# A change to a kernel

A Trainium2 kernel in raw Bass. Each change is traced through the code before it is run; then its result is given, and at the end why.

## The kernel

This version passes the check below. Parts that the changes do not touch are left out, as marked.

~~~python
from contextlib import ExitStack
import concourse.bass as bass
from concourse import mybir
F32 = mybir.dt.float32
BF16 = mybir.dt.bfloat16
I16 = mybir.dt.int16
ALU = mybir.AluOpType
ACT = mybir.ActivationFunctionType
AX = mybir.AxisListType
P = 128
B, S, H = 4, 256, 256
SC = 1601
IC = H // P
NT = B * S // P
TB = S // P
D = 128
G = 8
HPG = 2
NQ = TB * HPG
KT = (SC + P - 1) // P
TAIL = SC - (KT - 1) * P
NGB = G * B
WCOLS = 2 * HPG * D + 4 * D
CQ, CQX, CK, CV, CKX = 0, 256, 512, 640, 768
STAGE = 2 * IC * SC + 4 * IC * S
FF, NE = 128, 8
EH = NE // 2
NH1, D1 = 32, 8
HQ, R = NH1 // 4, 4 * D1
VC = 16
NBITS = 4
# ... lines 32 to 34 left out
ROUND_INT = 1.5 * 2.0 ** 23
NCH = 2 * G * HPG
WIDE = 8 * H
THREE = ((0, 0), (0, 1), (1, 0))
COLS = ["ln_w", "ln_b", "s_q", "s_qx", "s_k", "s_v"]
DCOLS = ["qln_w", "qln_b", "qxln_w", "qxln_b", "kln_w", "kln_b", "kxln_w", "kxln_b"]
SCAL = ["wq", "wqx", "wk", "wv", "pw", "pin", "gx0", "gx1", "gf0", "gf1", "scale", "bscale"]
KINDS = (("q", "wq", CQ, 256), ("qx", "wqx", CQX, 256), ("k", "wk", CK, 128), ("v", "wv", CV, 128))
SEMS = """
pe_end act_end dve_end pool_end sp_end
x_in const_in w_in0 w_in1 ctx_in0 ctx_in1 w_out0 w_out1 ctx_out0 ctx_out1 xq_out0 xq_out1 row_out
ident_zero ident_done mhalf_done rsm_made gate_tanh consts_ready
ln_stats ln_aggr ln_eps ln_rs ln_out xw_turned xw_done
w_hi w_lo_dve w_lo_pool ctx_hi ctx_lo_dve ctx_lo_pool
xq_scaled xq_clip xq_exp xq_mag xq_add xq_done
ld0 ld1 rsm_in0 rsm_in1
pa_full kn_full v_hi v_lo st_done mv_done rs_eps rs_pow nm_raw nm_done normed tk_full k_hi k_t32 k_lo
bank_full mx_part negmax exp_x exp_s tp_full p_hi p_lo tv_done sum_read pv_free clipped y_exp y_mag y_add yq_done
ty_full ty_done fill_done
wp_in0 wp_in1 wp_hi wp_lo proj_done proj_added
fw_in fw_tanh fw_coef fw_step fw_bias
ffn_in ln2_turned ln2_hi ln2_lo ln2_x32 gate_full gate_exp rank_done route_step
up_full f_tanh f_mid f_act f_gate f_turned g_hi g_lo down_full f_added
l1w_in l1w_hi l1w_lo l1_zero l1_eps6 l1_ld0 l1_ld1
xst_done xmv_done xrs_eps xrs_done xn_done xt_full xT_hi xT_lo
l1_pa l1_kn l1_sq l1_ss l1_rr0 l1_rr l1_sqrt l1_rec l1_v l1_hd l1_s0 stack_up stk_full qk_done
l1_s l1_exp l1_pv l1_os l1_ot l1_den l1_att l1_x
last_full last_mul last_add out_done
""".split()
class Mem:
    pass
def beside(j):
    return j % 3 == 1
def tb_turns():
    order = [("k", c) for c in range(10)]
    def step(it, n):
        if it < NGB and n % 2 and n // 2 >= 2:
            order.append(("k", 10 * it + n // 2 - 2))
    for n in range(4 * NGB):
        it, q = n // 4, n % 4
        last = n - 1
        for g in range(2):
            if last >= 0:
                order.append(("p", 4 * last + g))
        step(it + 1, 6 * q)
        step(it + 1, 6 * q + 1)
        step(it + 1, 6 * q + 2)
        for g in range(2, 4):
            if last >= 0:
                order.append(("p", 4 * last + g))
        step(it + 1, 6 * q + 3)
        step(it + 1, 6 * q + 4)
        if q == 1 and it:
            order.append(("y", it - 1))
        step(it + 1, 6 * q + 5)
    order += [("p", 4 * (4 * NGB - 1) + g) for g in range(4)] + [("y", NGB - 1)]
    turns = {}
    for i, user in enumerate(order):
        turns[user] = (i % 2, order[i - 2] if i >= 2 else None)
    return turns
TB_TURN = tb_turns()
def stage_begin(e, s, n):
    e.wait_ge(s["pe_end"], n)
    e.wait_ge(s["act_end"], n)
    e.wait_ge(s["dve_end"], n)
    e.wait_ge(s["pool_end"], n)
    e.wait_ge(s["sp_end"], n)
def build(nc, A, out):
    m = Mem()
    whole = ExitStack()
    with whole:
        s = {n: whole.enter_context(nc.semaphore(n)) for n in SEMS}
        m.A, m.out = A, out
        m.w_split = nc.dram_tensor("w_split", (G, P, 2 * IC * WCOLS), BF16, kind="Internal").ap()
        m.stage_d = nc.dram_tensor("stage_d", (B, P, STAGE), BF16, kind="Internal").ap()
        m.rsm_d = nc.dram_tensor("rsm_d", (P, 2 * G * HPG), F32, kind="Internal").ap()
# ... lines 111 to 117 left out
def allocate(nc, m, whole):
    def sb(ctx, name, shape, dt):
        return ctx.enter_context(nc.sbuf_tensor(name, shape, dt))
    def ps(name, shape, dt):
        return whole.enter_context(nc.psum_tensor(name, shape, dt))
    m.x = sb(whole, "x", [P, NT, H], F32)
    m.ident = sb(whole, "ident", [P, P], F32)
    m.identb = sb(whole, "identb", [P, P], BF16)
    m.mhalf = sb(whole, "mhalf", [P, 64], F32)
    m.cols = sb(whole, "cols", [P, len(COLS) * IC], F32)
# ... lines 128 to 135 left out
    m.score = ps("score", [P, 4 * 512], F32)
    m.tb = [ps("tb0", [P, 512], F32), ps("tb1", [P, 512], F32)]
    m.pv = ps("pv", [P, 512], F32)
    m.pa = ps("pa", [P, 512], F32)
    with ExitStack() as attn:
        m.catq = sb(attn, "catq", [P, NGB * 2 * NQ * P], BF16)
        with ExitStack() as c:
            m.smc = sb(c, "smc", [P, 2 * G * HPG], F32)
# ... lines 144 to 156 left out
        with ExitStack() as c:
            m.rsm = [sb(c, f"rsm{i}", [P, 2 * HPG * D], F32) for i in range(2)]
            m.stage = [sb(c, f"stage{i}", [P, STAGE], BF16) for i in range(2)]
            m.wsb = [sb(c, f"wsb{i}", [P, 2, IC, WCOLS], BF16) for i in range(2)]
            m.QT = [sb(c, f"QT{i}", [P, 2, 2, NQ * P], BF16) for i in range(2)]
            m.KS = [sb(c, f"KS{i}", [P, 2, S], BF16) for i in range(2)]
            m.VS = [sb(c, f"VS{i}", [P, 2, TB, D], BF16) for i in range(2)]
            m.KX = [sb(c, f"KX{i}", [P, 2, SC], BF16) for i in range(2)]
            m.VX = [sb(c, f"VX{i}", [P, 2, KT, D], BF16) for i in range(2)]
            m.P32 = [sb(c, f"P32_{i}", [P, SC + S], F32) for i in range(2)]
            m.PT = [sb(c, f"PT{i}", [P, 2, 512], BF16) for i in range(2)]
            m.kn = [sb(c, f"kn{i}", [P, 512], F32) for i in range(3)]
            m.t32 = [sb(c, f"t32_{i}", [P, 512], F32) for i in range(2)]
            m.ast = [sb(c, f"a_st{i}", [P, 4, 6], F32) for i in range(3)]
            m.amv = [sb(c, f"a_mv{i}", [P, 4, 2], F32) for i in range(3)]
            m.ars = [sb(c, f"a_rs{i}", [P, 4], F32) for i in range(3)]
            m.anm = [sb(c, f"a_nm{i}", [P, 4], F32) for i in range(3)]
            m.mxp = [sb(c, f"mxp{i}", [P, 2], F32) for i in range(2)]
            m.nmx = [sb(c, f"nmx{i}", [P, 2], F32) for i in range(2)]
            m.sums = [sb(c, f"sums{i}", [P, 2], F32) for i in range(2)]
            m.rsum = [sb(c, f"rsum{i}", [P, 2], F32) for i in range(2)]
            m.yq = sb(c, "yq", [P, 2, NQ, P], BF16)
            m.ye = sb(c, "ye", [P, 2, P], BF16)
            m.ym = sb(c, "ym", [P, 2, P], F32)
            m.yt = sb(c, "yt", [P, 2, P], F32)
        with ExitStack() as c:
            m.raw = [sb(c, f"raw{i}", [P, WIDE], F32) for i in range(2)]
            m.wp = sb(c, "wp", [P, 2, NCH * H], BF16)
            m.w13 = sb(c, "w13", [P, 2, 2, IC, NE * FF], BF16)
            m.w2 = sb(c, "w2", [P, 2, NE, H], BF16)
            m.b_pb = sb(c, "b_pb", [P, H, NBITS], F32)
            m.b_nb = sb(c, "b_nb", [P, H, NBITS], F32)
            m.b_bits = sb(c, "b_bits", [P, 3, NBITS], F32)
            m.b_w32 = sb(c, "b_w32", [P, IC, H], F32)
            m.b_coef = sb(c, "b_coef", [P, NBITS], F32)
            m.wg = sb(c, "wg", [P, IC, NE], F32)
            m.brow = sb(c, "brow", [P, NE], F32)
            m.f_xn = sb(c, "f_xn", [P, NT, H], F32)
            m.f_xT = sb(c, "f_xT", [P, 2, IC, NT * P], BF16)
            m.f_x32 = sb(c, "f_x32", [P, IC, NT * P], F32)
# ... lines 197 to 226 left out
def col(m, n, ic):
    at = COLS.index(n) * IC + ic
    return m.cols[:, at:at + 1]
def dcol(m, n):
    return m.dcols[:, DCOLS.index(n):DCOLS.index(n) + 1]
def sc(m, n):
    return m.scal[:, SCAL.index(n):SCAL.index(n) + 1]
def flat(t):
    return t.rearrange("p a b -> p (a b)")
def sp_prologue(e, m, s):
    A = m.A
# ... lines 238 to 242 left out
    def load_weights(g):
        p = g % 2
        if g >= 2:
            e.wait_ge(s["w_hi"], 10 * (g - 1))
            e.wait_ge(s["w_lo_dve"], 8 * (g - 1))
            e.wait_ge(s["w_lo_pool"], 2 * (g - 1))
        e.dma_start(m.wf[p][:, :, :], A["w_all"][g]).then_inc(s[f"w_in{p}"], 16)
    def load_context(c):
        p, b, ic = c % 2, c // IC, c % IC
        if c >= 2:
            e.wait_ge(s["ctx_lo_dve"], c - 1)
            e.wait_ge(s["ctx_lo_pool"], c - 1)
        e.dma_start(m.cf[p][:, :], A["ctxT"][:, ic, b, :]).then_inc(s[f"ctx_in{p}"], 16)
# ... lines 256 to 290 left out
def pool_layernorm(e, m, s, k, eps):
    e.wait_ge(s["ln_aggr"], k + 1)
    e.tensor_scalar(m.rs[:, :], m.mv[:, :, 1], eps, None, ALU.add).then_inc(s["ln_eps"], 1)
    e.wait_ge(s["ln_eps"], k + 1)
    e.tensor_tensor(m.rs[:, :], m.rs[:, :], m.mhalf[:, 0:NT], ALU.pow).then_inc(s["ln_rs"], 1)
# ... lines 296 to 329 left out
def dve_prologue(e, m, s):
    e.wait_ge(s["ident_done"], 1)
    e.tensor_copy(m.identb[:, :], m.ident[:, :])
    e.wait_ge(s["const_in"], 64)
    e.reciprocal(m.rsmc[:, :], m.smc[:, :]).then_inc(s["rsm_made"], 1)
    e.wait_ge(s["gate_tanh"], 1)
    e.tensor_scalar(m.gate[:, 0:1], m.gate[:, 0:1], sc(m, "pw"), sc(m, "pin"), ALU.mult, ALU.mult)
    for n in range(4):
        e.tensor_scalar(m.dcols[:, n:n + 1], m.dcols[:, n:n + 1], float(D) ** -0.5, None, ALU.mult)
    for n, (kind, ws, _, _) in enumerate(KINDS):
        at = COLS.index("s_" + kind) * IC
        e.tensor_scalar(m.win[:, n * IC:(n + 1) * IC], m.cols[:, at:at + IC], sc(m, ws), None, ALU.mult)
    e.reciprocal(m.rin[:, :], m.cols[:, 2 * IC:6 * IC]).then_inc(s["consts_ready"], 1)
    e.wait_ge(s["x_in"], 16)
# ... lines 344 to 346 left out
    for ic in range(IC):
        for q in range(2):
            bank = 2 * ic + q
            e.wait_ge(s["xw_turned"], bank + 1)
            e.tensor_scalar(m.xw[:, ic, q * 512:(q + 1) * 512], m.score[:, bank * 512:(bank + 1) * 512],
                            col(m, "ln_w", ic), col(m, "ln_b", ic), ALU.mult, ALU.add).then_inc(s["xw_done"], 1)
    for g in range(G):
# ... lines 354 to 364 left out
        if g % 2 == 1:
# ... lines 366 to 369 left out
            e.wait_ge(s["xq_clip"], n + 1)
            e.tensor_scalar(m.ex[:, :, :].bitcast(I16), y[:, :, :].bitcast(I16), 0x7F80, None,
                            ALU.bitwise_and).then_inc(s["xq_exp"], 1)
            e.wait_ge(s["xq_exp"], n + 1)
# ... lines 374 to 378 left out
            e.tensor_tensor(y[:, :, :], m.y32[:, :, :], m.mag[:, :, :], ALU.subtract).then_inc(s["xq_done"], 1)
    for t in m.tb:
        e.memset(t[:, :], 0.0)
    e.drain().then_inc(s["dve_end"], 1)
# ... lines 383 to 410 left out
def pe_prologue(e, m, s):
    e.wait_ge(s["ident_done"], 1)
    e.wait_ge(s["ln_out"], 2)
    for ic in range(IC):
        for q in range(2):
            bank = 2 * ic + q
            for t in range(4):
                at = bank * 512 + t * P
                i = e.transpose(m.score[:, at:at + P], m.xn[:, 4 * q + t, ic * P:(ic + 1) * P], m.ident[:, :])
            i.then_inc(s["xw_turned"], 1)
    e.drain().then_inc(s["pe_end"], 1)
def ctx_op(m, p, part, ic, a, b):
    o = (part * IC + ic) * SC
    return m.stage[p][:, o + a:o + b]
def xq_op(m, p, kind, ic, a, b):
    o = 2 * IC * SC + (kind * IC + ic) * S
    return m.stage[p][:, o + a:o + b]
def chunk_shape(j):
    if j < 2:
        return 4, D, P
    if j == 2:
        return 2, D, P
    k2 = min(2, KT - 2 * (j - 3))
    return k2, 2 * D, (P if k2 == 2 else TAIL)
def chunk_dst(m, it, j, part):
    p = it % 2
    if j < 2:
        return m.QT[p][:, j, part, :]
    if j == 2:
        return m.KS[p][:, part, :]
    blocks, _, rows = chunk_shape(j)
    at = 2 * (j - 3) * P
    return m.KX[p][:, part, at:at + (blocks - 1) * P + rows]
def chunk_norm(j):
    return "qln" if j == 0 else "qxln" if j == 1 else "kln" if j == 2 else "kxln"
def value_src_dst(m, c, part):
    it, j = c // 10, c % 10
    p, b = it % 2, c % 3
    if j == 2:
        return m.kn[b][:, 256:512].rearrange("p (s d) -> p s d", s=2), m.VS[p][:, part, :, :]
    k2, _, rows = chunk_shape(j)
    c0 = 2 * (j - 3)
    src = m.kn[b][0:rows, 0:k2 * 256].rearrange("p (s c) -> p s c", s=k2)[:, :, D:2 * D]
    return src, m.VX[p][0:rows, part, c0:c0 + k2, :]
def wait_tb(e, s, turn):
    _, before = TB_TURN[turn]
    if before is None:
        return
    kind, n = before
    if kind == "p":
        e.wait_ge(s["p_lo"], n + 1)
    elif kind == "y":
        e.wait_ge(s["ty_done"], n + 1)
    elif beside(n % 10 + 2):
        e.wait_ge(s["k_t32"], 3 * (n // 10) + (n % 10 - 2) // 3 + 1)
    else:
        e.wait_ge(s["k_hi"], n + 1)
def sp_attention(e, m, s):
    stage_begin(e, s, 1)
    def load(it):
        p, g, b = it % 2, it // B, it % B
        if it >= 2:
            e.wait_ge(s["pa_full"], 10 * (it - 1))
        e.dma_start(m.stage[p][:, :], m.stage_d[b]).then_inc(s[f"ld{p}"], 16)
        e.dma_start(m.wsb[p][:, :, :, :].rearrange("p a b c -> p (a b c)"), m.w_split[g]).then_inc(s[f"ld{p}"], 16)
    def load_rsm(it):
        p, g = it % 2, it // B
        if it >= 2:
            e.wait_ge(s["pv_free"], 4 * (it - 1))
        e.dma_start(m.rsm[p][:, :], m.rsm_d.rearrange("(g c) f -> g (c f)", g=G)[g:g + 1, :].partition_broadcast(
            P)).then_inc(s[f"rsm_in{p}"], 16)
    load(0)
    load(1)
    load_rsm(0)
    load_rsm(1)
    load(2)
    for it in range(1, NGB):
        if it + 2 < NGB:
            load(it + 2)
        if it + 1 < NGB and it >= 1:
            load_rsm(it + 1) if it + 1 >= 2 else None
    e.sem_inc(s["sp_end"], 1)
def pool_attention(e, m, s):
    stage_begin(e, s, 1)
    def step(it, n):
        if it >= NGB or n % 2 == 0:
            return
        j = n // 2
        if j < 10:
            c = 10 * it + j
            b = c % 3
            blocks, _, rows = chunk_shape(j)
            if j >= 2:
                v = 8 * it + j - 2
                src, lo = value_src_dst(m, c, 1)
                _, hi = value_src_dst(m, c, 0)
                e.wait_ge(s["v_hi"], v + 1)
                e.tensor_tensor(lo, src, hi, ALU.subtract).then_inc(s["v_lo"], 1)
            rs, nm = m.ars[b][0:rows, 0:blocks], m.anm[b][0:rows, 0:blocks]
            e.wait_ge(s["mv_done"], c + 1)
            e.tensor_scalar(rs, m.amv[b][0:rows, 0:blocks, 1], EPS5, None, ALU.add).then_inc(s["rs_eps"], 1)
            e.wait_ge(s["rs_eps"], c + 1)
            e.tensor_tensor(rs, rs, m.mhalf[0:rows, 0:blocks], ALU.pow).then_inc(s["rs_pow"], 1)
            e.wait_ge(s["rs_pow"], c + 1)
            e.tensor_tensor(nm, m.amv[b][0:rows, 0:blocks, 0], rs, ALU.mult).then_inc(s["nm_raw"], 1)
            e.wait_ge(s["nm_raw"], c + 1)
            e.tensor_scalar(nm, nm, -1.0, None, ALU.mult).then_inc(s["nm_done"], 1)
        if j >= 2:
            c = 10 * it + j - 2
            blocks, _, rows = chunk_shape(j - 2)
            width = (blocks - 1) * P + rows
            if beside(j):
                e.wait_ge(s["k_t32"], 3 * it + (j - 4) // 3 + 1)
            else:
                e.wait_ge(s["k_hi"], c + 1)
            e.tensor_tensor(chunk_dst(m, it, j - 2, 1), m.t32[c % 2][:, 0:width], chunk_dst(m, it, j - 2, 0),
                            ALU.subtract).then_inc(s["k_lo"], 1)
    def quantise(n):
        y = m.yq[:, :, n % NQ, :]
        e.wait_ge(s["y_exp"], n + 1)
        e.tensor_scalar(m.ym[:, :, :], m.ye[:, :, :], 2.0 ** -6, ROUND_F8, ALU.max, ALU.mult).then_inc(s["y_mag"], 1)
        e.wait_ge(s["y_mag"], n + 1)
        e.tensor_tensor(m.yt[:, :, :], y, m.ym[:, :, :], ALU.add).then_inc(s["y_add"], 1)
        e.wait_ge(s["y_add"], n + 1)
        e.tensor_tensor(y, m.yt[:, :, :], m.ym[:, :, :], ALU.subtract).then_inc(s["yq_done"], 1)
    for n in range(24):
        step(0, n)
    for n in range(4 * NGB):
        it, q = n // 4, n % 4
        for r in range(6):
            step(it + 1, 6 * q + r)
        if n:
            quantise(n - 1)
    quantise(4 * NGB - 1)
    e.drain().then_inc(s["pool_end"], 1)
def dve_attention(e, m, s):
    stage_begin(e, s, 1)
    def step(it, n):
        if it >= NGB or n % 2 == 0:
            return
        j, p = n // 2, it % 2
        if j < 10:
            c = 10 * it + j
            b = c % 3
            blocks, stride, rows = chunk_shape(j)
            if beside(j):
                width = 512 if j < 3 else 256 * blocks
                e.wait_ge(s["pa_full"], c + 1)
                if c >= 3:
                    e.wait_ge(s["tk_full"], c - 2)
                    e.wait_ge(s["v_lo"], values_before(c - 2))
                e.tensor_copy(m.kn[b][0:rows, 0:width], m.pa[0:rows, 0:width]).then_inc(s["kn_full"], 1)
            e.wait_ge(s["kn_full"], c + 1)
            if j >= 2:
                src, hi = value_src_dst(m, c, 0)
                if it >= 2:
                    e.wait_ge(s["tv_done"], 16 * (it - 1))
                e.tensor_copy(hi, src).then_inc(s["v_hi"], 1)
            for i in range(blocks - 1):
                e.bn_stats(m.ast[b][0:rows, i, :], m.kn[b][0:rows, i * stride:i * stride + D])
            i = blocks - 1
            e.bn_stats(m.ast[b][0:rows, i, :], m.kn[b][0:rows, i * stride:i * stride + D]).then_inc(s["st_done"], 1)
            e.wait_ge(s["st_done"], c + 1)
            for i in range(blocks - 1):
                e.bn_aggr(m.amv[b][0:rows, i, :], m.ast[b][0:rows, i, :])
            i = blocks - 1
            e.bn_aggr(m.amv[b][0:rows, i, :], m.ast[b][0:rows, i, :]).then_inc(s["mv_done"], 1)
        if j >= 2 and beside(j):
            c = 10 * it + j - 2
            blocks, _, rows = chunk_shape(j - 2)
            width = (blocks - 1) * P + rows
            w = chunk_norm(j - 2)
            e.wait_ge(s["k_hi"], c + 1)
            if c >= 2:
                e.wait_ge(s["k_lo"], c - 1)
            e.tensor_scalar(m.t32[c % 2][:, 0:width], m.tb[TB_TURN["k", c][0]][:, 0:width], dcol(m, w + "_w"),
                            dcol(m, w + "_b"), ALU.mult, ALU.add).then_inc(s["k_t32"], 1)
    def p_lo(n, g):
        bank, pt = m.tb[TB_TURN["p", 4 * n + g][0]], m.PT[g % 2]
        w = len(GROUPS[g]) * P
        e.wait_ge(s["p_hi"], 4 * n + g + 1)
        e.tensor_tensor(pt[:, 1, 0:w], bank[:, 0:w], pt[:, 0, 0:w], ALU.subtract).then_inc(s["p_lo"], 1)
    def finish(n):
        it, q, par = n // 4, n % 4, n % 2
        p, h = it % 2, q % HPG
        e.wait_ge(s["exp_s"], n + 1)
        e.reciprocal(m.rsum[par][:, :], m.sums[par][:, :]).then_inc(s["sum_read"], 1)
        e.wait_ge(s["sum_read"], n + 1)
        e.wait_ge(s["tv_done"], 4 * n + 4)
        e.wait_ge(s[f"rsm_in{p}"], 16 * (it // 2 + 1))
        if it:
            e.wait_ge(s["ty_full"], it)
        e.scalar_tensor_tensor(m.yq[:, 0, q, :], m.pv[:, 0:P], m.rsum[par][:, 0:1], m.rsm[p][:, h * D:(h + 1) * D],
                               ALU.mult, ALU.mult)
        e.scalar_tensor_tensor(m.yq[:, 1, q, :], m.pv[:, P:2 * P], m.rsum[par][:, 1:2],
                               m.rsm[p][:, (HPG + h) * D:(HPG + h + 1) * D], ALU.mult,
                               ALU.mult).then_inc(s["pv_free"], 1)
        e.wait_ge(s["pv_free"], n + 1)
        y = m.yq[:, :, q, :]
        e.tensor_scalar(y, y, FP8_MAX, -FP8_MAX, ALU.min, ALU.max).then_inc(s["clipped"], 1)
    def quantise(n):
        e.wait_ge(s["clipped"], n + 1)
        if n:
            e.wait_ge(s["yq_done"], n)
        e.tensor_scalar(m.ye[:, :, :].bitcast(I16), m.yq[:, :, n % NQ, :].bitcast(I16), 0x7F80, None,
                        ALU.bitwise_and).then_inc(s["y_exp"], 1)
    def turn_y(it):
        e.wait_ge(s["ty_full"], it + 1)
        e.tensor_copy(m.catq[:, it * 2 * NQ * P:(it + 1) * 2 * NQ * P],
                      m.tb[TB_TURN["y", it][0]][:, :].bitcast(BF16)).then_inc(s["ty_done"], 1)
    for n in range(24):
        step(0, n)
    for n in range(4 * NGB):
        it, q, par = n // 4, n % 4, n % 2
        if n:
            p_lo(n - 1, 0)
            p_lo(n - 1, 1)
        step(it + 1, 6 * q)
        e.wait_ge(s["bank_full"], 4 * n + 2)
        e.tensor_reduce(m.mxp[par][:, 0:1], m.score[:, 0:SPLITX], AX.X, ALU.max)
        step(it + 1, 6 * q + 1)
        step(it + 1, 6 * q + 2)
        e.wait_ge(s["bank_full"], 4 * n + 4)
        if n >= 2:
            e.wait_ge(s["exp_s"], n - 1)
        e.tensor_reduce(m.nmx[par][:, 1:2], m.score[:, SELF0:SELF0 + S], AX.X, ALU.max, negate=True)
        e.tensor_reduce(m.mxp[par][:, 1:2], m.score[:, SPLITX:SC], AX.X, ALU.max).then_inc(s["mx_part"], 1)
        e.wait_ge(s["mx_part"], n + 1)
        e.tensor_reduce(m.nmx[par][:, 0:1], m.mxp[par][:, :], AX.X, ALU.max, negate=True).then_inc(s["negmax"], 1)
        if n:
            p_lo(n - 1, 2)
            p_lo(n - 1, 3)
        step(it + 1, 6 * q + 3)
        step(it + 1, 6 * q + 4)
        if q == 1 and it:
            turn_y(it - 1)
        if n:
            finish(n - 1)
        step(it + 1, 6 * q + 5)
        if n:
            quantise(n - 1)
    n = 4 * NGB - 1
    for g in range(4):
        p_lo(n, g)
    finish(n)
    quantise(n)
    turn_y(NGB - 1)
    e.drain().then_inc(s["dve_end"], 1)
def values_before(c):
    return 8 * (c // 10) + max(0, c % 10 - 2)
def act_attention(e, m, s):
    stage_begin(e, s, 1)
    def step(it, n):
        if it >= NGB:
            return
        j, p = n // 2, it % 2
        if n % 2 == 0:
            if j >= 2:
                c = 10 * it + j - 2
                b = c % 3
                blocks, stride, rows = chunk_shape(j - 2)
                e.wait_ge(s["nm_done"], c + 1)
                for i in range(blocks):
                    row = m.kn[b][0:rows, i * stride:i * stride + D]
                    a = e.activation(row, row, ACT.Identity, bias=m.anm[b][0:rows, i:i + 1],
                                     scale=m.ars[b][0:rows, i:i + 1])
                a.then_inc(s["normed"], 1)
            return
        if j < 10 and not beside(j):
            c = 10 * it + j
            b = c % 3
            blocks, _, rows = chunk_shape(j)
            width = 512 if j < 3 else 256 * blocks
            e.wait_ge(s["pa_full"], c + 1)
            if c >= 3:
                e.wait_ge(s["tk_full"], c - 2)
                e.wait_ge(s["v_lo"], values_before(c - 2))
            e.copy(m.kn[b][0:rows, 0:width], m.pa[0:rows, 0:width]).then_inc(s["kn_full"], 1)
        if j >= 2:
            c = 10 * it + j - 2
            blocks, _, rows = chunk_shape(j - 2)
            width = (blocks - 1) * P + rows
            w = chunk_norm(j - 2)
            bank = m.tb[TB_TURN["k", c][0]][:, 0:width]
            e.wait_ge(s["tk_full"], c + 1)
            if not beside(j):
                if c >= 2:
                    e.wait_ge(s["k_lo"], c - 1)
                e.activation(m.t32[c % 2][:, 0:width], bank, ACT.Identity, scale=dcol(m, w + "_w"),
                             bias=dcol(m, w + "_b"))
            if it >= 2:
                e.wait_ge(s["bank_full"], 16 * (it - 1))
            e.activation(chunk_dst(m, it, j - 2, 0), bank, ACT.Identity, scale=dcol(m, w + "_w"),
                         bias=dcol(m, w + "_b")).then_inc(s["k_hi"], 1)
    def p_hi(n, g):
        w = len(GROUPS[g]) * P
        e.wait_ge(s["tp_full"], 4 * n + g + 1)
        if 4 * n + g >= 2:
            e.wait_ge(s["tv_done"], 4 * n + g - 1)
        e.copy(m.PT[g % 2][:, 0, 0:w], m.tb[TB_TURN["p", 4 * n + g][0]][:, 0:w]).then_inc(s["p_hi"], 1)
    for n in range(24):
        step(0, n)
    for n in range(4 * NGB):
        it, q, par = n // 4, n % 4, n % 2
        if n:
            p_hi(n - 1, 0)
# ... lines 717 to 724 left out
        if n >= 2:
            e.wait_ge(s["tp_full"], 4 * (n - 1))
            e.wait_ge(s["sum_read"], n - 1)
        e.activation(m.P32[par][:, 0:SC], m.score[:, 0:SC], ACT.Exp, bias=m.nmx[par][:, 0:1],
                     accum_out=m.sums[par][:, 1:2]).then_inc(s["exp_x"], 1)
        e.activation(m.P32[par][:, SC:SC + S], m.score[:, SELF0:SELF0 + S], ACT.Exp, bias=m.nmx[par][:, 1:2],
                     accum_out=m.sums[par][:, 0:1]).then_inc(s["exp_s"], 1)
        step(it + 1, 6 * q + 3)
        step(it + 1, 6 * q + 4)
        step(it + 1, 6 * q + 5)
    for g in range(4):
        p_hi(4 * NGB - 1, g)
    e.drain().then_inc(s["act_end"], 1)
SELF0 = 3 * 512 + P
BANKS = [[(1, 0, 512, 0)], [(1, 512, 1024, 512)], [(1, 1024, 1536, 1024)], [(1, 1536, SC, 1536), (0, 0, S, SELF0)]]
SPLITX = 1024
CHUNKS = [(1, t, t * P, P if t < KT - 1 else TAIL) for t in range(KT)] + [(0, t, SC + t * P, P) for t in range(TB)]
GROUPS = [CHUNKS[0:4], CHUNKS[4:8], CHUNKS[8:12], CHUNKS[12:15]]
BANK_NEEDS = (5, 7, 9, 10)
def pe_attention(e, m, s):
    stage_begin(e, s, 1)
    def product(dst, it, kind, tt, c0, width):
        p = it % 2
        for n, (ic, part) in enumerate((i, j) for i in range(IC) for j in range(2)):
            i = e.matmul(dst, xq_op(m, p, kind, ic, tt * P, (tt + 1) * P), m.wsb[p][:, part, ic, c0:c0 + width],
                         start=(n == 0), stop=(n == 3))
        return i
    def step(it, n):
        if it >= NGB or n % 2 == 0:
            return
        j, p = n // 2, it % 2
        if j < 10:
            c = 10 * it + j
            if j == 0:
                e.wait_ge(s[f"ld{p}"], 32 * (it // 2 + 1))
            if c:
                e.wait_ge(s["kn_full"], c)
            if j < 2:
                for tt in range(TB):
                    i = product(m.pa[:, tt * 256:(tt + 1) * 256], it, j, tt, (CQ, CQX)[j], 256)
            elif j == 2:
                for tt in range(TB):
                    product(m.pa[:, tt * P:(tt + 1) * P], it, 2, tt, CK, D)
                    i = product(m.pa[:, 256 + tt * P:256 + (tt + 1) * P], it, 3, tt, CV, D)
            else:
                k2, _, rows = chunk_shape(j)
                for h in range(k2):
                    t = 2 * (j - 3) + h
                    for k, (ic, a, w) in enumerate((ic, a, w) for ic in range(IC) for a, w in THREE):
                        i = e.matmul(m.pa[0:rows, h * 256:(h + 1) * 256], ctx_op(m, p, a, ic, t * P, t * P + rows),
                                     m.wsb[p][:, w, ic, CKX:CKX + 256], start=(k == 0), stop=(k == 5))
            i.then_inc(s["pa_full"], 1)
        if j >= 2:
            c = 10 * it + j - 2
            blocks, stride, rows = chunk_shape(j - 2)
            bank, b = m.tb[TB_TURN["k", c][0]], c % 3
            e.wait_ge(s["normed"], c + 1)
            wait_tb(e, s, ("k", c))
            for i in range(blocks):
                t = e.transpose(bank[:, i * P:i * P + rows], m.kn[b][0:rows, i * stride:i * stride + D],
                                m.ident[0:rows, 0:rows])
            t.then_inc(s["tk_full"], 1)
    def scores(n, bank):
        it, q = n // 4, n % 4
        p = it % 2
        if q == 0:
            e.wait_ge(s["k_lo"], 10 * it + BANK_NEEDS[bank])
        if n:
            e.wait_ge(s["exp_s" if bank == 3 else "exp_x"], n)
        for kind, a, b, at in BANKS[bank]:
            keys = m.KX[p] if kind else m.KS[p]
            for k, (qp, kp) in enumerate(((0, 0), (0, 1), (1, 0))):
                i = e.matmul(m.score[:, at:at + b - a], m.QT[p][:, kind, qp, q * P:(q + 1) * P], keys[:, kp, a:b],
                             start=(k == 0), stop=(k == 2))
        i.then_inc(s["bank_full"], 1)
    def turn_p(n, g):
        bank = m.tb[TB_TURN["p", 4 * n + g][0]]
        if g == 0:
            e.wait_ge(s["exp_s"], n + 1)
        wait_tb(e, s, ("p", 4 * n + g))
        for k, (_, _, at, keys) in enumerate(GROUPS[g]):
            i = e.transpose(bank[0:keys, k * P:(k + 1) * P], m.P32[n % 2][:, at:at + keys], m.ident[:, :])
        i.then_inc(s["tp_full"], 1)
    def times_v(n, g):
        it = n // 4
        p = it % 2
        if g == 0:
            if n % 4 == 0:
                e.wait_ge(s["v_lo"], 8 * (it + 1))
            if n:
                e.wait_ge(s["pv_free"], n)
        e.wait_ge(s["p_lo"], 4 * n + g + 1)
        for k, (kind, t, _, keys) in enumerate(GROUPS[g]):
            V = m.VX[p] if kind else m.VS[p]
            at = P if kind else 0
            end = KT - 1 if kind else TB - 1
            for r, (a, v) in enumerate(((0, 0), (0, 1), (1, 0))):
                i = e.matmul(m.pv[:, at:at + D], m.PT[g % 2][0:keys, a, k * P:(k + 1) * P], V[0:keys, v, t, :],
                             start=(t == 0 and r == 0), stop=(t == end and r == 2))
        i.then_inc(s["tv_done"], 1)
    def turn_y(it):
        bank = m.tb[TB_TURN["y", it][0]][:, :].bitcast(BF16)
        e.wait_ge(s["yq_done"], 4 * (it + 1))
        wait_tb(e, s, ("y", it))
        for k in range(2 * NQ):
            i = e.transpose(bank[:, k * P:(k + 1) * P], m.yq[:, k // NQ, k % NQ, :], m.identb[:, :])
        i.then_inc(s["ty_full"], 1)
    for n in range(24):
        step(0, n)
    for n in range(4 * NGB):
        it, q = n // 4, n % 4
        if n:
            turn_p(n - 1, 0)
        scores(n, 0)
        if n:
            turn_p(n - 1, 1)
        scores(n, 1)
        step(it + 1, 6 * q)
        step(it + 1, 6 * q + 1)
        if n:
            times_v(n - 1, 0)
        scores(n, 2)
        scores(n, 3)
        step(it + 1, 6 * q + 2)
        if n:
            turn_p(n - 1, 2)
            times_v(n - 1, 1)
            turn_p(n - 1, 3)
        step(it + 1, 6 * q + 3)
        step(it + 1, 6 * q + 4)
        if q == 1 and it:
            turn_y(it - 1)
        if n:
            times_v(n - 1, 2)
            times_v(n - 1, 3)
        step(it + 1, 6 * q + 5)
    for g in range(4):
        turn_p(4 * NGB - 1, g)
        times_v(4 * NGB - 1, g)
    turn_y(NGB - 1)
    e.drain().then_inc(s["pe_end"], 1)
def accumulators(m):
    return [m.score[:, t * 512:t * 512 + H] for t in range(4)] + [b[:, 0:H] for b in (*m.tb, m.pv, m.pa)]
def raw_parts(m):
    A = m.A
    out = [(flat(A["wprojT"][:, c * 8:(c + 1) * 8, :]), m.wp[:, 0, c * WIDE:(c + 1) * WIDE],
            m.wp[:, 1, c * WIDE:(c + 1) * WIDE]) for c in range(NCH // 8)]
    out += [(flat(A[n]), flat(m.w13[:, i, 0, :, :]), flat(m.w13[:, i, 1, :, :])) for i, n in enumerate(("w1T", "w3T"))]
    return out + [(flat(A["w2T"]), flat(m.w2[:, 0, :, :]), flat(m.w2[:, 1, :, :]))]
def sp_middle(e, m, s):
    A = m.A
    stage_begin(e, s, 2)
    for k, (src, _, _) in enumerate(raw_parts(m)):
        if k >= 2:
            e.wait_ge(s["wp_lo"], k - 1)
        e.dma_start(m.raw[k % 2][:, :], src).then_inc(s[f"wp_in{k % 2}"], 16)
    e.wait_ge(s["wp_lo"], 7)
    e.dma_start(m.raw[0][:, :], A["pweight"].rearrange("p a b c -> p (a b c)")).then_inc(s["wp_in0"], 16)
# ... lines 883 to 889 left out
def pool_middle(e, m, s):
    stage_begin(e, s, 2)
    for k in range(NE):
        i = e.memset(m.route["rank"][:, :, k:k + 1], float(NE - k))
    i.then_inc(s["rank_done"], 1)
    pool_layernorm(e, m, s, 2, EPS5)
    e.drain().then_inc(s["pool_end"], 1)
def dve_ffn_weights(e, m, s):
    step = [0]
    def then(i):
        step[0] += 1
        i.then_inc(s["fw_step"], 1)
        e.wait_ge(s["fw_step"], step[0])
    bits, coef = m.b_bits, m.b_coef
    e.wait_ge(s["fw_coef"], 1)
    then(e.tensor_scalar(coef[:, :], coef[:, :], 1.0, None, ALU.add))
    then(e.reciprocal(coef[:, :], coef[:, :]))
    then(e.tensor_tensor(coef[:, :], coef[:, :], bits[:, 0, :], ALU.mult))
# ... lines 908 to 925 left out
def dve_router(e, m, s):
    t, mx = m.route, m.r_mx
    step = [0]
    def then(i):
        step[0] += 1
        i.then_inc(s["route_step"], 1)
        e.wait_ge(s["route_step"], step[0])
    def wide(ap):
        return ap.unsqueeze(2).broadcast_to([P, NT, NE])
    e.wait_ge(s["ffn_in"], 32)
    e.wait_ge(s["gate_exp"], 1)
    then(e.tensor_scalar(t["ex"][:, :, :], t["ex"][:, :, :], 1.0, None, ALU.add))
    then(e.reciprocal(t["sig"][:, :, :], t["ex"][:, :, :]))
    then(e.tensor_tensor(t["s1"][:, :, :], t["sig"][:, :, :], m.brow[:, :].unsqueeze(1).broadcast_to([P, NT, NE]),
# ... lines 940 to 954 left out
def dve_middle(e, m, s):
# ... lines 956 to 989 left out
    def turn(n):
        i = n % 2
        e.wait_ge(s["g_hi"], n + 1)
        e.tensor_tensor(m.f_gT[i][:, 1, :], m.tb[i][:, :], m.f_gT[i][:, 0, :], ALU.subtract).then_inc(s["g_lo"], 1)
    def down(n):
        if n % 2 == 0:
            return
        t = n // 2
        e.wait_ge(s["down_full"], n + 1)
        e.scalar_tensor_tensor(m.x[:, t, :], (m.pv, m.pa)[t % 2][:, 0:H], m.gate[:, 2:3], m.x[:, t, :], ALU.mult,
                               ALU.add).then_inc(s["f_added"], 1)
    for n in range(2 * NT + 2):
# ... lines 1002 to 1008 left out
def act_middle(e, m, s):
# ... lines 1010 to 1021 left out
    for k in range(4):
        ic, q = k // 2, k % 2
        at = slice(q * 512, (q + 1) * 512)
        bank = m.score[:, k * 512:(k + 1) * 512]
        e.wait_ge(s["ln2_turned"], k + 1)
        e.copy(m.f_xT[:, 0, ic, at], bank).then_inc(s["ln2_hi"], 1)
        e.wait_ge(s["ln2_lo"], k + 1)
        e.copy(m.f_x32[:, ic, at], bank).then_inc(s["ln2_x32"], 1)
    e.wait_ge(s["gate_full"], 1)
    e.activation(m.route["ex"][:, :, :].rearrange("p a b -> p (a b)"), m.pv[:, 0:NT * NE], ACT.Exp,
                 scale=-1.0).then_inc(s["gate_exp"], 1)
    def up(n):
        i = n % 2
        e.wait_ge(s["up_full"], 2 * n + 1)
        if n >= 2:
            e.wait_ge(s["f_gate"], n - 1)
        e.activation(m.f_th[i][:, :], m.score[:, 2 * i * 512:(2 * i + 1) * 512], ACT.Tanh,
                     scale=0.5).then_inc(s["f_tanh"], 1)
    def turn(n):
        i = n % 2
        e.wait_ge(s["f_turned"], n + 1)
        if n >= 2:
            e.wait_ge(s["down_full"], n - 1)
        e.copy(m.f_gT[i][:, 0, :], m.tb[i][:, :]).then_inc(s["g_hi"], 1)
    for n in range(2 * NT + 1):
        if n < 2 * NT:
# ... lines 1048 to 1051 left out
def pe_middle(e, m, s):
    stage_begin(e, s, 2)
    acc = accumulators(m)
    for quarter in range(NCH // 8):
        e.wait_ge(s["wp_lo"], quarter + 1)
        for t in range(NT):
            b, tt = t // TB, t % TB
            for chunk in range(8 * quarter, 8 * (quarter + 1)):
                g, x_, h = chunk // (2 * HPG), chunk // HPG % 2, chunk % HPG
                at = ((g * B + b) * 2 * NQ + (x_ * TB + tt) * HPG + h) * P
                for part in range(2):
                    last = (chunk, part) == (NCH - 1, 1)
                    i = e.matmul(acc[t], m.catq[:, at:at + P], m.wp[:, part, chunk * H:(chunk + 1) * H],
                                 start=(chunk == 0 and part == 0), stop=last)
            if quarter == NCH // 8 - 1:
                i.then_inc(s["proj_done"], 1)
# ... lines 1068 to 1077 left out
    for t in range(NT):
        for ic in range(IC):
            i = e.matmul(m.pv[:, t * NE:(t + 1) * NE], m.f_x32[:, ic, t * P:(t + 1) * P], m.wg[:, ic, :],
                         start=(ic == 0), stop=(ic == IC - 1))
    i.then_inc(s["gate_full"], 1)
    def up(n):
        t, hf, i = n // 2, n % 2, n % 2
        if n == 0:
            e.wait_ge(s["wp_lo"], 7)
        if n >= 2:
            e.wait_ge(s["f_act"], n - 1)
        for w in range(2):
            bank = m.score[:, (2 * i + w) * 512:(2 * i + w + 1) * 512]
            for k, (ic, a, b) in enumerate((ic, a, b) for ic in range(IC) for a, b in THREE):
                r = e.matmul(bank, m.f_xT[:, a, ic, t * P:(t + 1) * P], m.w13[:, w, b, ic, hf * 512:(hf + 1) * 512],
                             start=(k == 0), stop=(k == 5))
            r.then_inc(s["up_full"], 1)
    def turn(n):
        i = n % 2
        e.wait_ge(s["f_gate"], n + 1)
        if n >= 2:
            e.wait_ge(s["g_lo"], n - 1)
        for j in range(EH):
            r = e.transpose(m.tb[i][:, j * P:(j + 1) * P], m.f_g[i][:, j * FF:(j + 1) * FF], m.ident[:, :])
        r.then_inc(s["f_turned"], 1)
    def down(n):
        t, hf, i = n // 2, n % 2, n % 2
        acc = (m.pv, m.pa)[t % 2]
        e.wait_ge(s["g_lo"], n + 1)
        if n == 0:
            e.wait_ge(s["gate_exp"], 1)
        if t >= 2 and hf == 0:
            e.wait_ge(s["f_added"], t - 1)
        for j in range(EH):
# ... lines 1112 to 1125 left out
def l1_slots(n):
    out = []
    if n == 0:
        out.append(("norm_start", 0))
    if n == 1:
        out.append(("norm_end", 0))
    for c in range(L1C):
        if c < TB and n == 2 + 3 * c:
            out.append(("turn_x", c))
        if n == 3 + 3 * c:
            out.append(("product", c))
        if n == 7 + 3 * c:
            out.append(("stack", c))
    for c in range(L1C):
        if n == 9 + 3 * c:
            out.append(("finish", c))
    return out
L1_SLOTS = 3 + 3 * (L1C - 1) + 7
def l1_rows(c):
    return TAIL if c == L1C - 1 else P
def sp_layer1(e, m, s):
    A = m.A
    stage_begin(e, s, 3)
    wf = l1_raw(m)
    e.dma_start(wf, A["l1_wT"]).then_inc(s["l1w_in"], 16)
    for b in range(B):
        if b >= 2:
            e.wait_ge(s["l1_pa"], L1C * (b - 1))
        e.dma_start(m.stg[b % 2][:, :, :, :].rearrange("p a b c -> p (a b c)"),
                    m.stage_d[b, :, 0:2 * IC * SC]).then_inc(s[f"l1_ld{b % 2}"], 16)
    e.sem_inc(s["sp_end"], 1)
def l1_raw(m):
    return m.V1[1][:, :, :, :].rearrange("p a b c -> p (a b c)")[:, 0:IC * 3 * H].rearrange("p (i c) -> p i c", i=IC)
def pool_layer1(e, m, s):
# ... lines 1160 to 1167 left out
    def prepare(b, n):
        for what, c in l1_slots(n):
            if what == "norm_start":
                e.wait_ge(s["xmv_done"], b + 1)
                e.tensor_scalar(m.l1_rs[:, :], m.l1_mv[:, :, 1], EPS5, None, ALU.add).then_inc(s["xrs_eps"], 1)
                e.wait_ge(s["xrs_eps"], b + 1)
                e.tensor_tensor(m.l1_rs[:, :], m.l1_rs[:, :], m.mhalf[:, 0:TB], ALU.pow).then_inc(s["xrs_done"], 1)
            elif what == "product" and b:
                k, rows = L1C * b + c, l1_rows(c)
                ss, rr = m.l1_ss[k % 3][0:rows, :], m.l1_rr[k % 3][0:rows, :]
# ... lines 1178 to 1185 left out
def dve_layer1(e, m, s):
# ... lines 1187 to 1190 left out
    e.memset(m.eps6[:, :], EPS6).then_inc(s["l1_eps6"], 1)
    e.memset(m.pv[:, :], 0.0).then_inc(s["l1_eps6"], 1)
    def prepare(b, n):
        p = b % 2
        for what, c in l1_slots(n):
# ... lines 1196 to 1198 left out
            if what == "norm_start":
# ... lines 1200 to 1205 left out
                i.then_inc(s["xmv_done"], 1)
            elif what == "norm_end":
                e.wait_ge(s["xrs_done"], b + 1)
                e.wait_ge(s["xmv_done"], b + 1)
# ... lines 1210 to 1214 left out
                i.then_inc(s["xn_done"], 1)
            elif what == "turn_x":
                e.wait_ge(s["xT_hi"], TB * b + c + 1)
                e.tensor_tensor(m.l1_xT[:, 1, :, :].rearrange("p i t -> p (i t)"), m.tb[0][:, 0:IC * P],
                                m.l1_xT[:, 0, :, :].rearrange("p i t -> p (i t)"),
                                ALU.subtract).then_inc(s["xT_lo"], 1)
            elif what == "product":
                e.wait_ge(s["l1_kn"], k + 1)
                e.tensor_tensor(m.l1_sq[0:rows, :], kn[0:rows, :], kn[0:rows, :], ALU.mult).then_inc(s["l1_sq"], 1)
# ... lines 1224 to 1226 left out
                if b == 0:
                    rr = m.l1_rr[k % 3][0:rows, :]
                    e.wait_ge(s["l1_sqrt"], c + 1)
                    e.reciprocal(rr, rr).then_inc(s["l1_rec"], 1)
            elif what == "stack":
                st = m.l1_stack[k % 2]
                twice = heads.unsqueeze(2).broadcast_to([rows, NH1, 2, D1])
# ... lines 1234 to 1249 left out
            elif what == "finish":
# ... lines 1251 to 1261 left out
                else:
                    at = (c - TB) * P
                    e.tensor_copy(m.KT1[p][:, :, at:at + rows], bank).then_inc(s["qk_done"], 1)
    def copied(b, hq):
        h = HQ * b + hq
        e.wait_ge(s["l1_pv"], L1S * b + KT * (hq + 1))
        if h >= 2:
            e.wait_ge(s["l1_ot"], h - 1)
        e.tensor_copy(m.OS[h % 2][:, :], m.pv[:, 0:S]).then_inc(s["l1_os"], 1)
    def third(b, hq):
        h = HQ * b + hq
        v = m.tb[0][:, 0:TB * P].rearrange("p (t h c) -> p t h c", t=TB, h=4)
        xs = m.x[:, TB * b:TB * (b + 1), hq * R:(hq + 1) * R]
        e.wait_ge(s["l1_ot"], h + 1)
        e.reciprocal(m.den[:, :, :], v[:, :, :, D1]).then_inc(s["l1_den"], 1)
        e.wait_ge(s["l1_den"], h + 1)
        e.tensor_tensor(m.att[:, :, :, :], v[:, :, :, 0:D1],
                        m.den[:, :, :].unsqueeze(3).broadcast_to([P, TB, 4, D1]), ALU.mult).then_inc(s["l1_att"], 1)
        e.wait_ge(s["l1_att"], h + 1)
        e.scalar_tensor_tensor(xs, m.att[:, :, :, :].rearrange("p t h d -> p t (h d)"), m.gate[:, 1:2], xs, ALU.mult,
                               ALU.add).then_inc(s["l1_x"], 1)
# ... lines 1283 to 1294 left out
def act_layer1(e, m, s):
# ... lines 1296 to 1298 left out
    def prepare(b, n):
        p = b % 2
        for what, c in l1_slots(n):
            k, rows = L1C * b + c, l1_rows(c)
            if what == "turn_x":
                e.wait_ge(s["xt_full"], TB * b + c + 1)
                if b or c:
                    q = TB * b + c
                    e.wait_ge(s["l1_pa"], L1C * ((q - 1) // TB) + (q - 1) % TB + 1)
                e.copy(m.l1_xT[:, 0, :, :].rearrange("p i t -> p (i t)"), m.tb[0][:, 0:IC * P]).then_inc(s["xT_hi"], 1)
            elif what == "product":
                e.wait_ge(s["l1_pa"], k + 1)
# ... lines 1311 to 1325 left out
    def first(b, i):
        k = L1S * b + i
        rows = TAIL if i % KT == KT - 1 else P
        e.wait_ge(s["l1_s"], k + 1)
        if k >= 3:
            e.wait_ge(s["l1_pv"], k - 2)
        e.activation(m.P1[k % 3][0:rows, :], m.score[0:rows, (k % 2) * 1024:(k % 2 + 1) * 1024], ACT.Exp,
                     scale=float(D1) ** -0.5).then_inc(s["l1_exp"], 1)
# ... lines 1334 to 1402 left out
    def second(b, i):
        p, hq, t, k = b % 2, i // KT, i % KT, L1S * b + i
        rows = P if t < KT - 1 else TAIL
        e.wait_ge(s["l1_exp"], k + 1)
        if t == 0:
            h = HQ * b + hq
            e.wait_ge(s["l1_os"], h) if h else e.wait_ge(s["l1_eps6"], 2)
        for j in range(4):
            r = e.matmul(m.pv[j * R:j * R + VC, 0:S], m.V1[p][0:rows, t, 4 * hq + j, :],
                         m.P1[k % 3][0:rows, j * S:(j + 1) * S], start=(t == 0), stop=(t == KT - 1),
                         skip_group_check=True)
        r.then_inc(s["l1_pv"], 1)
    def third(b, hq):
        h = HQ * b + hq
        e.wait_ge(s["l1_os"], h + 1)
        if hq == 0:
            e.wait_ge(s["xT_lo"], TB * min(B, b + 2))
        if h:
            e.wait_ge(s["l1_att"], h)
        for tt in range(TB):
            r = e.transpose(m.tb[0][:, tt * P:(tt + 1) * P], m.OS[h % 2][:, tt * P:(tt + 1) * P], m.ident[:, :])
        r.then_inc(s["l1_ot"], 1)
# ... lines 1425 to 1439 left out
def sp_last(e, m, s):
    stage_begin(e, s, 4)
    for t in range(NT):
        e.wait_ge(s["last_add"], t + 1)
        e.dma_start(m.out[t * P:(t + 1) * P, :], m.x[:, t, :]).then_inc(s["out_done"], 16)
    e.wait_ge(s["out_done"], 16 * NT)
def pool_last(e, m, s):
    stage_begin(e, s, 4)
    pool_layernorm(e, m, s, 3, EPS5)
# ... lines 1449 to 1463 left out
def act_last(e, m, s):
    stage_begin(e, s, 4)
    for k in range(4):
        ic, q = k // 2, k % 2
        e.wait_ge(s["ln2_turned"], 4 + k + 1)
        e.copy(m.g_xT[:, 0, ic, q * 512:(q + 1) * 512], m.score[:, k * 512:(k + 1) * 512]).then_inc(s["ln2_hi"], 1)
# ... lines 1470 to 1486 left out
def sp_program(e, m, s):
    sp_prologue(e, m, s)
    sp_attention(e, m, s)
    sp_middle(e, m, s)
    sp_layer1(e, m, s)
    sp_last(e, m, s)
def pool_program(e, m, s):
    pool_prologue(e, m, s)
    pool_attention(e, m, s)
    pool_middle(e, m, s)
    pool_layer1(e, m, s)
    pool_last(e, m, s)
def dve_program(e, m, s):
    dve_prologue(e, m, s)
    dve_attention(e, m, s)
    dve_middle(e, m, s)
    dve_layer1(e, m, s)
    dve_last(e, m, s)
def act_program(e, m, s):
    act_prologue(e, m, s)
    act_attention(e, m, s)
    act_middle(e, m, s)
    act_layer1(e, m, s)
    act_last(e, m, s)
def pe_program(e, m, s):
    pe_prologue(e, m, s)
    pe_attention(e, m, s)
    pe_middle(e, m, s)
    pe_layer1(e, m, s)
    pe_last(e, m, s)
def kernel(**inputs):
# ... lines 1518 to 1522 left out
    for name, a in layout(np, inputs).items():
        arrays["in_" + name] = a
        A[name] = nc.dram_tensor("in_" + name, a.shape, mybir.dt.from_np(a.dtype), kind="ExternalInput").ap()
    out = nc.dram_tensor("out_0", (B * S, H), F32, kind="ExternalOutput").ap()
# ... lines 1527 to 1532 left out
    def chunked(w):
        return w.reshape(w.shape[0] // P, P, -1).transpose(1, 0, 2)
# ... lines 1535 to 1570 left out
~~~

## The check

Each version is built for the chip and then run in the instruction-level simulator with its race detector on. The run must end, and the outputs must be finite and agree with the reference within bounds. A version can fail by a data race, a semaphore race, a deadlock, NaN or inf, wrong values, a read of memory that it has not written, or a refusal by the build. The simulator fills memory that was never written with NaN and refuses most reads of bytes that still belong to an earlier tile.

## Change 1, to the kernel above

~~~diff
--- before.py
+++ after.py
@@ -50,7 +50,7 @@
 ld0 ld1 rsm_in0 rsm_in1
 pa_full kn_full v_hi v_lo st_done mv_done rs_eps rs_pow nm_raw nm_done normed tk_full k_hi k_t32 k_lo
 bank_full mx_part negmax exp_x exp_s tp_full p_hi p_lo tv_done sum_read pv_free clipped y_exp y_mag y_add yq_done
-ty_full ty_done fill_done
+ty_done0 ty_done1
 wp_in0 wp_in1 wp_hi wp_lo proj_done proj_added
 fw_in fw_tanh fw_coef fw_step fw_bias
 ffn_in ln2_turned ln2_hi ln2_lo ln2_x32 gate_full gate_exp rank_done route_step
@@ -84,10 +84,8 @@
                 order.append(("p", 4 * last + g))
         step(it + 1, 6 * q + 3)
         step(it + 1, 6 * q + 4)
-        if q == 1 and it:
-            order.append(("y", it - 1))
         step(it + 1, 6 * q + 5)
-    order += [("p", 4 * (4 * NGB - 1) + g) for g in range(4)] + [("y", NGB - 1)]
+    order += [("p", 4 * (4 * NGB - 1) + g) for g in range(4)]
     turns = {}
     for i, user in enumerate(order):
         turns[user] = (i % 2, order[i - 2] if i >= 2 else None)
@@ -175,7 +173,7 @@
             m.nmx = [sb(c, f"nmx{i}", [P, 2], F32) for i in range(2)]
             m.sums = [sb(c, f"sums{i}", [P, 2], F32) for i in range(2)]
             m.rsum = [sb(c, f"rsum{i}", [P, 2], F32) for i in range(2)]
-            m.yq = sb(c, "yq", [P, 2, NQ, P], BF16)
+            m.yq = [sb(c, f"yq{i}", [P, 2, NQ, P], BF16) for i in range(2)]
             m.ye = sb(c, "ye", [P, 2, P], BF16)
             m.ym = sb(c, "ym", [P, 2, P], F32)
             m.yt = sb(c, "yt", [P, 2, P], F32)
@@ -459,8 +457,6 @@
     kind, n = before
     if kind == "p":
         e.wait_ge(s["p_lo"], n + 1)
-    elif kind == "y":
-        e.wait_ge(s["ty_done"], n + 1)
     elif beside(n % 10 + 2):
         e.wait_ge(s["k_t32"], 3 * (n // 10) + (n % 10 - 2) // 3 + 1)
     else:
@@ -479,6 +475,11 @@
             e.wait_ge(s["pv_free"], 4 * (it - 1))
         e.dma_start(m.rsm[p][:, :], m.rsm_d.rearrange("(g c) f -> g (c f)", g=G)[g:g + 1, :].partition_broadcast(
             P)).then_inc(s[f"rsm_in{p}"], 16)
+    def turn_y(it):
+        e.wait_ge(s["yq_done"], 4 * (it + 1))
+        e.dma_start_transpose(
+            m.catq[:, it * 2 * NQ * P:(it + 1) * 2 * NQ * P].rearrange("p (k q) -> p k q", q=P),
+            m.yq[it % 2][:, :, :, :].rearrange("p a b d -> p (a b d)")).then_inc(s[f"ty_done{it % 2}"], 16)
     load(0)
     load(1)
     load_rsm(0)
@@ -489,6 +490,10 @@
             load(it + 2)
         if it + 1 < NGB and it >= 1:
             load_rsm(it + 1) if it + 1 >= 2 else None
+        turn_y(it - 1)
+    turn_y(NGB - 1)
+    e.wait_ge(s["ty_done0"], 8 * NGB)
+    e.wait_ge(s["ty_done1"], 8 * NGB)
     e.sem_inc(s["sp_end"], 1)
 def pool_attention(e, m, s):
     stage_begin(e, s, 1)
@@ -526,7 +531,7 @@
             e.tensor_tensor(chunk_dst(m, it, j - 2, 1), m.t32[c % 2][:, 0:width], chunk_dst(m, it, j - 2, 0),
                             ALU.subtract).then_inc(s["k_lo"], 1)
     def quantise(n):
-        y = m.yq[:, :, n % NQ, :]
+        y = m.yq[n // 4 % 2][:, :, n % NQ, :]
         e.wait_ge(s["y_exp"], n + 1)
         e.tensor_scalar(m.ym[:, :, :], m.ye[:, :, :], 2.0 ** -6, ROUND_F8, ALU.max, ALU.mult).then_inc(s["y_mag"], 1)
         e.wait_ge(s["y_mag"], n + 1)
@@ -598,26 +603,22 @@
         e.wait_ge(s["sum_read"], n + 1)
         e.wait_ge(s["tv_done"], 4 * n + 4)
         e.wait_ge(s[f"rsm_in{p}"], 16 * (it // 2 + 1))
-        if it:
-            e.wait_ge(s["ty_full"], it)
-        e.scalar_tensor_tensor(m.yq[:, 0, q, :], m.pv[:, 0:P], m.rsum[par][:, 0:1], m.rsm[p][:, h * D:(h + 1) * D],
+        if it >= 2:
+            e.wait_ge(s[f"ty_done{p}"], 16 * (it // 2))
+        e.scalar_tensor_tensor(m.yq[p][:, 0, q, :], m.pv[:, 0:P], m.rsum[par][:, 0:1], m.rsm[p][:, h * D:(h + 1) * D],
                                ALU.mult, ALU.mult)
-        e.scalar_tensor_tensor(m.yq[:, 1, q, :], m.pv[:, P:2 * P], m.rsum[par][:, 1:2],
+        e.scalar_tensor_tensor(m.yq[p][:, 1, q, :], m.pv[:, P:2 * P], m.rsum[par][:, 1:2],
                                m.rsm[p][:, (HPG + h) * D:(HPG + h + 1) * D], ALU.mult,
                                ALU.mult).then_inc(s["pv_free"], 1)
         e.wait_ge(s["pv_free"], n + 1)
-        y = m.yq[:, :, q, :]
+        y = m.yq[p][:, :, q, :]
         e.tensor_scalar(y, y, FP8_MAX, -FP8_MAX, ALU.min, ALU.max).then_inc(s["clipped"], 1)
     def quantise(n):
         e.wait_ge(s["clipped"], n + 1)
         if n:
             e.wait_ge(s["yq_done"], n)
-        e.tensor_scalar(m.ye[:, :, :].bitcast(I16), m.yq[:, :, n % NQ, :].bitcast(I16), 0x7F80, None,
+        e.tensor_scalar(m.ye[:, :, :].bitcast(I16), m.yq[n // 4 % 2][:, :, n % NQ, :].bitcast(I16), 0x7F80, None,
                         ALU.bitwise_and).then_inc(s["y_exp"], 1)
-    def turn_y(it):
-        e.wait_ge(s["ty_full"], it + 1)
-        e.tensor_copy(m.catq[:, it * 2 * NQ * P:(it + 1) * 2 * NQ * P],
-                      m.tb[TB_TURN["y", it][0]][:, :].bitcast(BF16)).then_inc(s["ty_done"], 1)
     for n in range(24):
         step(0, n)
     for n in range(4 * NGB):
@@ -642,8 +643,6 @@
             p_lo(n - 1, 3)
         step(it + 1, 6 * q + 3)
         step(it + 1, 6 * q + 4)
-        if q == 1 and it:
-            turn_y(it - 1)
         if n:
             finish(n - 1)
         step(it + 1, 6 * q + 5)
@@ -654,7 +653,6 @@
         p_lo(n, g)
     finish(n)
     quantise(n)
-    turn_y(NGB - 1)
     e.drain().then_inc(s["dve_end"], 1)
 def values_before(c):
     return 8 * (c // 10) + max(0, c % 10 - 2)
@@ -822,13 +820,6 @@
                 i = e.matmul(m.pv[:, at:at + D], m.PT[g % 2][0:keys, a, k * P:(k + 1) * P], V[0:keys, v, t, :],
                              start=(t == 0 and r == 0), stop=(t == end and r == 2))
         i.then_inc(s["tv_done"], 1)
-    def turn_y(it):
-        bank = m.tb[TB_TURN["y", it][0]][:, :].bitcast(BF16)
-        e.wait_ge(s["yq_done"], 4 * (it + 1))
-        wait_tb(e, s, ("y", it))
-        for k in range(2 * NQ):
-            i = e.transpose(bank[:, k * P:(k + 1) * P], m.yq[:, k // NQ, k % NQ, :], m.identb[:, :])
-        i.then_inc(s["ty_full"], 1)
     for n in range(24):
         step(0, n)
     for n in range(4 * NGB):
@@ -852,8 +843,6 @@
             turn_p(n - 1, 3)
         step(it + 1, 6 * q + 3)
         step(it + 1, 6 * q + 4)
-        if q == 1 and it:
-            turn_y(it - 1)
         if n:
             times_v(n - 1, 2)
             times_v(n - 1, 3)
@@ -861,7 +850,6 @@
     for g in range(4):
         turn_p(4 * NGB - 1, g)
         times_v(4 * NGB - 1, g)
-    turn_y(NGB - 1)
     e.drain().then_inc(s["pe_end"], 1)
 def accumulators(m):
     return [m.score[:, t * 512:t * 512 + H] for t in range(4)] + [b[:, 0:H] for b in (*m.tb, m.pv, m.pa)]
~~~

### Trace

1. Hunks in order.
- Semaphores: `ty_full ty_done fill_done` become `ty_done0 ty_done1`.
- `tb_turns`: the "y" users leave the order of the two `m.tb` banks.
- `allocate`: `yq` becomes two buffers.
- `wait_tb`: the "y" branch goes.
- `sp_attention`: a new `turn_y` issues a DMA transpose from `m.yq[it % 2]` into `m.catq`, called in the loop and once after it; two waits precede `sp_end`.
- `pool_attention.quantise`: indexes `m.yq[n // 4 % 2]`.
- `dve_attention`: `finish` waits `ty_done{p}` and writes `m.yq[p]`; `quantise` is indexed the same way; `turn_y` and its calls go.
- `pe_attention`: `turn_y` and its calls go.

2. Names. Every printed use of `ty_full`, and of `ty_done` without a digit, is in a removed or rewritten line. `fill_done` has no printed user. Left-out lines, such as part of act_attention, are not shown. `s[f"ty_done{it % 2}"]` resolves to the two new names in `SEMS`.

3. Bank order. Does the new `tb_turns` list still match what PE issues? For each n PE runs turn_p 0 and 1, steps 6q, 6q+1, 6q+2, turn_p 2 and 3, then steps 6q+3, 6q+4, 6q+5. The list appends p0, p1, three steps, p2, p3, three steps. The `scores` and `times_v` calls between them use other banks. After the loop p0..p3 of n=127 match the tail. ACT, DVE and PE all look the bank up in the same `TB_TURN`, so no engine is left on an old parity.

4. Could the denser order deadlock at q=1, where "y" used to sit between k2 and k3? At q=1, step 7 is j=3 (k1), step 9 is k2 and step 11 is k3. The list there is p0 p1 k1 p2 p3 k2 k3. At q=3, steps 19, 21 and 23 give p0 p1 k7 p2 p3 k8 k9. `beside(j)` is false, true, false for j=3,4,5 and again for j=9,10,11. The q=1 neighbourhood therefore takes the shape of q=3, with the same engines releasing each slot: k3 waits `p_lo` of p3, the next p0 waits `k_t32` of k2, and the next p1 waits `k_hi` of k3. ACT produces `k_hi` for k3 in step 6q+5 before its p_hi of the next n; DVE produces `k_t32` for k2 in step 6q+3, before the next n. No release needs a later PE instruction.

5. Bank contents. `p_lo` and `p_hi` read all 128 partitions even for the 65-row tail. `dve_prologue` zeroes both banks with `e.memset(t[:, :], 0.0)`, so removing the y writes leaves no unwritten byte.

6. SP progress, NGB=32. Trip it=1: `load(3)` waits pa_full >= 20, reached by the it=1 chunks that PE runs in n=0..3; `load_rsm(2)` waits pv_free >= 4, raised by finish(3) at n=4; `turn_y(0)` waits yq_done >= 4, from Pool's quantise(3) at n=4. Trip it=2: `load(4)` waits pa_full >= 30 (n=4..7), `load_rsm(3)` waits pv_free >= 8, `turn_y(1)` waits yq_done >= 8, both met at n=8. Does a later load come too late? Trip it=3 issues `load(5)` after that; PE first needs ld for it=5 at n=16. Middle trip it=16: `load(18)` needs pa_full >= 170, whose chunks run in n=60..63; `turn_y(15)` needs yq_done >= 64, met at n=64.

7. The other half of that loop is DVE waiting on the transposes. `finish(8)` (it=2, p=0) waits ty_done0 >= 16, which is turn_y(0), issued on work no later than n=4. `finish(12)` (it=3) waits ty_done1 >= 16, turn_y(1), which needs pv_free 8 and yq_done 8: finish(7) and quantise(7), both before finish(12). Last: it=31 waits ty_done1 >= 240, i.e. turn_y of it=1,3,..,29, fifteen transposes. SP reaches turn_y(29) after `load_rsm(31)`, pv_free >= 120. Every dependency points to a smaller n, so there is no cycle.

8. Tail counts. The loop's last trip, it=31, issues turn_y(30), and turn_y(31) follows. Each parity has 16 transposes at 16, which is 256 = 8*NGB. Both waits come before `e.sem_inc(s["sp_end"], 1)`, and `pe_middle` reads `m.catq` only after `stage_begin(e, s, 2)`. Those bytes have landed.

9. Can two transposes mix their partial increments on one semaphore? The Trainium skill's DMA page warns that two DMAs in flight on one semaphore can satisfy a wait early. turn_y(2) uses ty_done0, like turn_y(0). It waits yq_done >= 12, which follows quantise(8), clipped, and finish(8), which itself waited ty_done0 >= 16. One transfer per semaphore is in flight, so the two-name split keeps every wait exact.

10. Buffer reuse of `yq`. Writers of yq[0]: DVE `scalar_tensor_tensor` and the clip in finish(0..3), then Pool's subtraction in place, then the DMA reads. DVE to Pool is ordered by `y_exp`, Pool to DMA by yq_done (Pool's own count of four per group, 4*(it+1)), DMA to the DVE rewrite by ty_done0. In it=1 the writes go to yq[1], so `if it >= 2` is the right first guard. `quantise(4..7)` uses n//4%2 = 1 on both engines, agreeing with `p`. `ye`, `ym` and `yt` keep their yq_done ordering.

11. Values. Source flattened: [128, 1024], column (x*NQ+q)*128+d. Destination [128, 8, 128] with k = x*4+q. The removed PE code wrote block k as the transpose of `m.yq[:, k // NQ, k % NQ, :]`, destination columns k*128.. . A blockwise transpose gives out[d, k, row] = in[row, k*128+d], the same layout `pe_middle` reads at `((g*B+b)*2*NQ + (x_*TB+tt)*HPG + h)*P`. Does the method treat a 1024-wide source and a three-dimensional destination that way? No printed line spells it out; the shapes agree with that reading.

12. Transpose legality. The Trainium skill on DMA asks for an HWDGE queue, an SBUF destination, a 2-byte dtype, a partition count in multiples of 16 and 32-byte alignment. `e` is SP, catq is SBUF, dtype is BF16, partitions 128; each catq slice starts at it*2048 bytes from its base. The base addresses themselves depend on allocator padding, which is not printed. All transposes come from SP alone, so the warning about two transposing streams does not arise; ordinary loads beside them are allowed, and no remote writes are printed.

13. Space: one more 2048-byte buffer per partition. Printed attention tensors with catq and x come to about 204000 bytes against about 212992, with a few left-out lines in `allocate`. The total cannot be formed exactly, but the growth is small.

14. Weighing. Semaphore counts, loop progress, buffer reuse and bank turns all close on printed lines. The riskiest new access is the DMA's read of `m.yq[it % 2]` against DVE's rewrite two iterations later, closed by `e.wait_ge(s[f"ty_done{p}"], 16 * (it // 2))`. What stays open is the builder's handling of the three-dimensional transpose and its alignment, where a refusal or wrong layout would be next likeliest. The forecast is that the version passes.

Verdict before the run: it passes the check (chance of passing: 75 in 100).

### Result

The version passed the check. It also gave the right result on a Trainium2 chip.

## Why change 1 passed

A near version failed with a semaphore race:

~~~text
SemaphoreRace: DVE (I-6145) waits for semaphore $178 ty_done >= 16, which can be met by SP (I-209) (incremented it to 16) and also by SP (I-216) (incremented it to 32): on hardware the wait may pass after either.
~~~

From that version to this one:

~~~diff
--- before.py
+++ after.py
@@ -51,5 +51,5 @@
 pa_full kn_full v_hi v_lo st_done mv_done rs_eps rs_pow nm_raw nm_done normed tk_full k_hi k_t32 k_lo
 bank_full mx_part negmax exp_x exp_s tp_full p_hi p_lo tv_done sum_read pv_free clipped y_exp y_mag y_add yq_done
-ty_done fill_done
+ty_done0 ty_done1
 wp_in0 wp_in1 wp_hi wp_lo proj_done proj_added
 fw_in fw_tanh fw_coef fw_step fw_bias
@@ -480,5 +480,5 @@
         e.dma_start_transpose(
             m.catq[:, it * 2 * NQ * P:(it + 1) * 2 * NQ * P].rearrange("p (k q) -> p k q", q=P),
-            m.yq[it % 2][:, :, :, :].rearrange("p a b d -> p (a b d)")).then_inc(s["ty_done"], 16)
+            m.yq[it % 2][:, :, :, :].rearrange("p a b d -> p (a b d)")).then_inc(s[f"ty_done{it % 2}"], 16)
     load(0)
     load(1)
@@ -493,5 +493,6 @@
         turn_y(it - 1)
     turn_y(NGB - 1)
-    e.wait_ge(s["ty_done"], 16 * NGB)
+    e.wait_ge(s["ty_done0"], 8 * NGB)
+    e.wait_ge(s["ty_done1"], 8 * NGB)
     e.sem_inc(s["sp_end"], 1)
 def pool_attention(e, m, s):
@@ -604,5 +605,5 @@
         e.wait_ge(s[f"rsm_in{p}"], 16 * (it // 2 + 1))
         if it >= 2:
-            e.wait_ge(s["ty_done"], 16 * (it - 1))
+            e.wait_ge(s[f"ty_done{p}"], 16 * (it // 2))
         e.scalar_tensor_tensor(m.yq[p][:, 0, q, :], m.pv[:, 0:P], m.rsum[par][:, 0:1], m.rsm[p][:, h * D:(h + 1) * D],
                                ALU.mult, ALU.mult)
~~~

The place most easily broken is the reuse of `yq` two iterations later: SP's `e.dma_start_transpose` reads `m.yq[it % 2]` while DVE's `finish` wants to overwrite it. The DVE line is `e.wait_ge(s[f"ty_done{p}"], 16 * (it // 2))`.

In the near version all transposes raised one `ty_done`. DVE's wait for 16 is, by `16 * (it - 1)`, the one at it=2, guarding yq[0]. The transpose of iteration 1 needs only `yq_done` >= 8, which finish(7) and quantise(7) supply without any need of finish(8), so it could be issued while the transpose of iteration 0 was still in flight. The message names the two increments, SP to 16 and SP to 32. The rule comes from the message and from the Trainium skill's DMA page: engines finish independently, so with two DMAs in flight on one semaphore a threshold may be reached by a mixture of both.

With one name per parity, the next transpose on `ty_done0` is iteration 2's. It waits `yq_done` >= 12, which needs finish(8) to finish(11), and finish(8) has already waited `ty_done0` >= 16. One transfer per semaphore is therefore in flight. The tail waits `8 * NGB` = 256 match 16 transposes of 16 on each name, ahead of `sp_end`.

The trace in hindsight. The forecast was right. Step 9 decided it, by chaining turn_y(2) through `yq_done` >= 12 and finish(8) back to `ty_done0` >= 16; steps 7, 8 and 10 supply the counts.

Step 10 holds as written: `y_exp` puts Pool's in-place work after DVE's, and DVE's next `ye` write rests on `yq_done`.

Step 11 guessed how the builder reads a [128, 1024] source with a three-dimensional destination, and step 12 left base alignment open; the pass and the correct chip result settle both for these shapes. Step 13 rested on left-out lines of `allocate`; the build's acceptance settles the space.

To carry over. When a copy moves to DMA with two buffers, check whether the second transfer is ordered after neither the first's completion nor the wait that counts it; if so, and that wait takes less than the total of both on one semaphore, give each buffer its own semaphore, as here, and recount every threshold per buffer.
